# A change to a kernel

A Trainium2 kernel in raw Bass. Each change is traced through the code before it is run; then its result is given, and at the end why.

## The inputs

From the reference program:

~~~python
kernel_name = 'mk_gnn_preln_d4_gnn_r8_9b9afd'
~~~

The reference program's inputs, by name, type and shape:

~~~text
x: float32 [1250, 512]
src: int32 [20000]
dst: int32 [20000]
L0_gnn_W_l: float32 [512, 512]
L0_gnn_b_l: float32 [512]
L0_gnn_W_r: float32 [512, 512]
L0_gnn_gamma: float32 [512]
L0_gnn_beta: float32 [512]
L1_gnn_norm1_g: float32 [512]
L1_gnn_norm1_b: float32 [512]
L1_gnn_norm2_g: float32 [512]
L1_gnn_norm2_b: float32 [512]
L1_gnn_W_conv: float32 [512, 512]
L1_gnn_b_conv: float32 [512]
L1_gnn_Wq: float32 [512, 512]
L1_gnn_Wk: float32 [512, 512]
L1_gnn_Wv: float32 [512, 512]
L1_gnn_Wo: float32 [512, 512]
L1_gnn_proj: float32 [256, 64]
L2_gnn_Ws: float32 [8, 512, 64]
L2_gnn_Wb: float32 [8, 64]
L2_gnn_a_w: float32 [8, 128]
L2_gnn_a_b: float32 [8]
L3_gnn_W: float32 [512, 1536]
~~~

## The kernel

This version passes the check below. Parts that the changes do not touch are left out, as marked.

~~~python
from contextlib import ExitStack
import concourse.bass as bass
from concourse import mybir
ALU = mybir.AluOpType
ACT = mybir.ActivationFunctionType
AX = mybir.AxisListType.X
F32, BF16, F16 = mybir.dt.float32, mybir.dt.bfloat16, mybir.dt.float16
I32, I16 = mybir.dt.int32, mybir.dt.int16
RMAX = bass.bass_isa.ReduceOp.max
N, E, D = 1250, 20000, 512
TILES, ROWS = 10, 125
KD = D // 128
CHUNK = 125
CHUNKS = E // CHUNK
PER = 4
PARTS = CHUNKS // PER
BODY = 6
STEPS = (CHUNKS + BODY - 1) // BODY
PADDED = CHUNKS + 2 * BODY
H, DH = 8, 64
VA = DH + 1
NPERF, MPERF = 256, 256
PB = NPERF // 128
# ... lines 24 to 29 stand in the diff
HEAD_HALF = 5
LEAD = 16
RINGS = 5
ROWS3 = 3
UP = 2.0 ** 15
TOP16 = 2.0 ** 14
LEAST = 2.0 ** -20
LOWEST = -2.0 ** 120
CAP = 2.0 ** 40
QUAD = 4
BARRED = 2.0 ** 100
HINT = 2.0 ** -25
FLOOR = -18.0
PIECES = ((0, 512), (512, 1024), (1024, N))
SIZE = {F32: 4, I32: 4, BF16: 2, F16: 2, I16: 2}
def wide_matmul(pe, ps, rows, lhsT, rhs, start, stop):
    for lo, hi in ((0, 512), (512, 1024), (1024, N)):
        mm = pe.matmul(ps[0:rows, lo:hi], lhsT, rhs[:, lo:hi], start=start, stop=stop, skip_group_check=True)
    return mm
def block_at(ps, rows, t):
    at = 512 * (t // 4) + ROWS * (t % 4)
    return ps[0:rows, at:at + ROWS]
def blocks_out(copy, dst, ps, rows):
    banks = ps[0:rows, :].rearrange("p (b c) -> p b c", b=3)
    copy(dst[:, 0:1000].rearrange("p (b c) -> p b c", b=2), banks[:, 0:2, 0:500])
    return copy(dst[:, 1000:N], banks[:, 2, 0:250])
def gnn_program(nc, a, out, layers=4):
    ctx = ExitStack()
    with ctx:
        def sb(name, shape, dt=F32):
            return ctx.enter_context(nc.sbuf_tensor(name, shape, dt))
        def sem(name):
            return ctx.enter_context(nc.semaphore(name))
        rows_kept = nc.dram_tensor("rows_kept", (2 * H, N), F32).ap()
        shift_kept = nc.dram_tensor("shift_kept", (H, 3 * N), BF16).ap()
        x_nm = sb("x_nm", [128, TILES, D])
        cnt = sb("cnt", [128, TILES, N], I16)
        cntT = sb("cntT", [128, TILES, N], I16)
        ident = sb("ident", [128, 128])
        ident_bf = sb("ident_bf", [128, 128], BF16)
        sel = sb("sel", [3 * TILES, TILES, 128], BF16)
        parts = sb("parts", [128, 3, TILES], BF16)
        split_rest = sb("split_rest", [128, TILES])
        sel_w = sb("sel_w", [128, 128], BF16)
        ident_neg = sb("ident_neg", [128, 128], BF16)
        wa = sb("wa", [128, KD, 2 * H])
        c16 = sb("c16", [128, 2 * H])
        c_col = sb("c_col", [2 * H, 1])
        w_row = sb("w_row", [3 * TILES, ROWS], BF16)
        b_max = sb("b_max", [128, 2, TILES])
        lift = sb("lift", [128, 2, TILES])
        hint_c = sb("hint_c", [128, 1])
        barred_c = sb("barred_c", [128, 1])
        bar_c = sb("bar_c", [128, 1])
        zero_bf = sb("zero_bf", [1, 512], BF16)
        deg_col = sb("deg_col", [128, TILES])
        row_sb = sb("row_sb", [3 * TILES, ROWS], BF16)
        bn6 = sb("bn6", [128, TILES, 6])
        mv = sb("mv", [128, TILES, 2])
        rstd = sb("rstd", [128, TILES])
        nbias = sb("nbias", [128, TILES])
        vec = sb("vec", [128, 8, KD])
        bl_c, ga0_c, be0_c, g1_c, b1_c, g2_c, b2_c, bc_c = [vec[:, i, :] for i in range(8)]
        bns = sb("bns", [128, KD, 3, 6])
        bnv = sb("bnv", [128, KD, 2])
        scl = sb("scl", [128, KD])
        shf = sb("shf", [128, KD])
        scl1 = sb("scl1", [128, KD])
        shf1 = sb("shf1", [128, KD])
        bounds_i = sb("bounds_i", [1, 2 * TILES + 2], I32)
        var_eps = sb("var_eps", [128, TILES])
        root = sb("root", [128, TILES])
        half_c = sb("half_c", [128, 2])
        keps_c = sb("keps_c", [128, 1])
        proj_nat = sb("proj_nat", [128, PB, 2 * DH])
# ... lines 105 to 117 left out
        mcol = sb("mcol", [128, TILES])
# ... lines 119 to 126 left out
        head_sum = sb("head_sum", [128, 2, HEAD_HALF, DH])
# ... lines 128 to 147 left out
        rdeg_b = region(11250, [N])
        pos_b = region(12500, [N])
        h_pair = [region(2560 * i, [TILES, D], F16) for i in range(2)]
        G = 13750
        h32 = [[region(G + o + 512 * i, [D]) for i in range(n)] for o, n in ((4760, TILES), (2048, HEAD_HALF))]
# ... lines 153 to 217 left out
        def log_tile(t):
            if t == TILES - 1:
                return log_last
            return (cnt, cntT)[t // HEAD_HALF][:, :, :].rearrange("p t n -> p (t n)").bitcast(F32)[:, N * (t % HEAD_HALF):N * (t % HEAD_HALF) + N]
        psW = [ctx.enter_context(nc.psum_tensor(f"wide{i}", [128, 1536], F32)) for i in range(2)]
        small = ctx.enter_context(nc.psum_tensor("small", [128, 1024], F32))
        psS = [small[:, 0:512], small[:, 512:1024]]
        def turn_ps(l, t):
            return psS[t % 2] if l in (0, 3) else psW[t % 2][:, 1024:1536]
        LN_PARTS = (((0, TILES),), ((0, HEAD_HALF), (HEAD_HALF, TILES)), ((0, HEAD_HALF), (HEAD_HALF, TILES)), ((0, TILES),))
# ... lines 228 to 232 left out
        def bank(i):
            if i in (2, 3):
                return psS[i - 2]
# ... lines 236 to 244 left out
        def acc_view(ps):
            return ps[0:ROWS, 0:1024].rearrange("p (u c) -> p u c", u=2)[:, :, 0:HEAD_HALF * VA].rearrange(
                "p u (t d) -> p u t d", d=VA)
        names = """w_gat_in x_in edges_in vec_in w_in wv_in wo_in edge_steps edge_turns
            consts_set hot0_made hot1_made hot2_made hot3_made hot4_made hot5_made
            hot0_free hot1_free hot2_free hot3_free hot4_free hot5_free tile_counted counts_f32 mask_made big_set counts_turning
            counts_turn_read deg_split deg_turned deg_row_out deg_wide ln_ready h_made h_turned hT_made
# ... lines 252 to 261 left out
        S = {n: sem(n) for n in names}
# ... lines 263 to 276 left out
        def split_cols(eng, done, dst, rest, src):
            part = [dst[:, i, :] if len(dst.shape) == 3 else dst[:, :, i, :] for i in range(3)]
            done(eng.tensor_copy(part[0], src))
            done(eng.tensor_tensor(rest, src, part[0], ALU.subtract))
            done(eng.tensor_copy(part[1], rest))
            return eng.tensor_tensor(part[2], rest, part[1], ALU.subtract)
        def shift_of(eng, done, h):
            s, w = (lift[0:ROWS, i, :] for i in range(2))
# ... lines 285 to 293 left out
            split_cols(eng, done, parts[0:ROWS, :, :], split_rest[0:ROWS, :], w).then_inc(S["shift_made"], 1)
        def has_big_count(eng):
            return eng.value_load(bounds_i[0:1, 2 * TILES + 1:2 * TILES + 2], min_val=0, max_val=1)
        @block.sync
        def _(sp):
# ... lines 299 to 339 left out
            for h in range(H):
# ... lines 341 to 343 left out
                if h >= 1:
                    sp.wait_ge(S["masked2"], TILES * (h - 1) + HEAD_HALF)
                shift_in(h, "shift_lo_in", 0, HEAD_HALF)
# ... lines 347 to 360 left out
                shift_in(h, "shift_hi_in", HEAD_HALF, TILES)
# ... lines 362 to 449 left out
        def _(act):
# ... lines 451 to 456 left out
            def turned_counts(t, r):
# ... lines 458 to 460 left out
                src = psS[n % 2][0:ROWS, 0:(hi - lo) * ROWS].rearrange("p (b c) -> p b c", b=hi - lo)
# ... lines 462 to 467 left out
            def scale_y():
                for lo, hi, blocks in ((0, 2, 2), (2, HEAD_HALF, KD), (HEAD_HALF, TILES, KD)):
# ... lines 470 to 473 left out
            def upper_part(l, t):
                act.wait_ge(S["h_made"], TILES * l + t + 1)
                act.mul(h_pair[0][0:ROWS, t, :], h32[l][t % len(h32[l])][0:ROWS, :], HS).then_inc(S["h1_made"], 1)
# ... lines 477 to 481 left out
            for t in range(TILES):
# ... lines 483 to 485 left out
                copy(cnt_f[t % 3][0:ROWS, :], psW[t % 2][0:ROWS, 0:N], accum_out=deg_col[0:ROWS, t:t + 1]).then_inc(S["counts_f32"], 1)
# ... lines 487 to 521 left out
            def widen(l, big=None):
                act.wait_ge(S["counts_turn_read"], 3 * TILES - 2)
                for k in range(KD):
                    for j in BY_ACT:
# ... lines 526 to 532 left out
                        if l == 0 and n == HEAD_HALF:
                            act.wait_ge(S["deg_turned"], 1)
                            copy(row_sb[:, :], psS[0][0:3 * TILES, 0:ROWS]).then_inc(S["deg_row_out"], 1)
                    if big is None:
                        act.wait_ge(S["big_set"], 1)
# ... lines 538 to 615 left out
            if layers >= 3:
# ... lines 617 to 635 left out
                for half in range(2):
                    act.wait_ge(S["rows_full"], half + 1)
                    nodes = slice(half * HEAD_HALF * ROWS, (half + 1) * HEAD_HALF * ROWS)
# ... lines 639 to 663 left out
            if layers >= 4:
# ... lines 665 to 667 left out
                def turned_up(t):
                    act.wait_ge(S["h_turned"], TILES * 3 + t + 1)
                    act.mul(hT_hi[:, :, t * ROWS:(t + 1) * ROWS], turn_ps(3, t)[:, 0:KD * ROWS].rearrange("p (k c) -> p k c", k=KD),
                            HS).then_inc(S["h1_made"], 1)
# ... lines 672 to 701 left out
                    if n >= 6 and n % 2 == 0:
                        pair = (n - 6) // 2
                        act.wait_ge(S["pv3_full"], pair + 1)
                        after(act, "folded3", pair - 1)
                        copy(o_sum[pair % 2], small[:, 0:2 * ROWS]).then_inc(S["o3_out"], 1)
                    if 2 <= n < H * TILES + 2:
                        upper(n - 2)
                    if n < H * TILES:
                        act.wait_ge(S["max3_made"], n + 1)
                        row = row3[n % ROWS3][0:ROWS, :]
                        act.activation(row, row, ACT.Exp, bias=neg_max[0:ROWS, n % TILES:n % TILES + 1], scale=unit[0:ROWS, 0:1],
                                       accum_out=den3[0:ROWS, n:n + 1]).then_inc(S["exp3_made"], 1)
                    if n == 0:
                        projected_up(2 * KD - 1)
            phase_end(act, 3)
        @block.vector
        def _(dve):
            done = Order(dve, S["dve_done"])
            tt, ts, stt = dve.tensor_tensor, dve.tensor_scalar, dve.scalar_tensor_tensor
            def take_wait():
                dve.sem_inc(S["waits_taken"], 1)
            def x_stats(t):
                return dve.bn_stats(bn6[0:ROWS, t, :], x_nm[0:ROWS, t, :])
            for t in range(TILES + 1):
                dve.memset(edge[:, t:t + 1], float(ROWS * t))
            done(dve.memset(e_col[:, :, CHUNKS:PADDED, 0], -1.0))
            dve.wait_ge(S["edges_in"], 32)
            dve.tensor_copy(e_f[0:PARTS, :, :], e_raw[0:PARTS, :, :]).then_inc(S["edge_steps"], 1)
            dve.wait_ge(S["edge_steps"], 1)
            own = e_f[0:PARTS, 0, :].rearrange("p (g e) -> p g e", g=PER)
            dve.tensor_reduce(chunk_most[0:PARTS, :], own, AX, ALU.max)
            done(dve.tensor_reduce(chunk_least[0:PARTS, :], own, AX, ALU.min))
            shape = [PARTS, PER, TILES]
            edges = [edge[0:PARTS, i:i + TILES].unsqueeze(1).to_broadcast(shape) for i in range(2)]
            tt(within[0][0:PARTS, :, :], chunk_most[0:PARTS, :].unsqueeze(2).to_broadcast(shape), edges[0], ALU.is_ge)
            done(tt(within[1][0:PARTS, :, :], chunk_least[0:PARTS, :].unsqueeze(2).to_broadcast(shape), edges[1], ALU.is_lt))
            tt(within[0][0:PARTS, :, :], within[0][0:PARTS, :, :], within[1][0:PARTS, :, :], ALU.mult).then_inc(S["edge_steps"], 1)
            dve.wait_ge(S["edge_turns"], 1)
            dve.wait_ge(S["consts_set"], 3)
            done(tt(ordered[0:TILES, :, :], psS[1][0:TILES, 0:CHUNKS].unsqueeze(1).to_broadcast([TILES, 2, CHUNKS]), order[0:TILES, :, :], ALU.mult))
            done(dve.tensor_reduce(ends2[0:TILES, :], ordered[0:TILES, :, :], AX, ALU.max))
            first_c, n_steps, width, last_c = (span2[0:TILES, i:i + 1] for i in range(4))
            ts(first_c, ends2[0:TILES, 1:2], -1.0, float(CHUNKS), ALU.mult, ALU.add)
            done(ts(last_c, ends2[0:TILES, 0:1], 1.0, -1.0, ALU.max, ALU.add))
            done(tt(first_c, first_c, last_c, ALU.min))
            done(tt(width, last_c, first_c, ALU.subtract))
            done(ts(passed[0:TILES, :], steps_at[0:TILES, :], width, None, ALU.is_le))
            done(dve.tensor_reduce(n_steps, passed[0:TILES, :], AX, ALU.add))
            ts(n_steps, n_steps, 1.0, 2.0, ALU.add, ALU.max).then_inc(S["edge_steps"], 1)
            dve.wait_ge(S["edge_turns"], 2)
            src = psS[0][0:ROWS, 0:2 * CHUNKS].rearrange("e (s g p) -> e s p g", s=2, g=PER)
            for s in range(2):
                c = dve.tensor_copy(e_col[0:ROWS, s, 0:CHUNKS, 0].rearrange("e (p g) -> e p g", g=PER), src[:, s, :, :])
            c.then_inc(S["edge_steps"], 1)
            dve.wait_ge(S["edge_turns"], 3)
            dve.tensor_copy(bounds_i[:, 0:2 * TILES + 1], psS[1][0:1, 256:256 + 2 * TILES + 1]).then_inc(S["edge_steps"], 1)
            dve.wait_ge(S["edge_steps"], 5)
            roots = [0]
            def rsqrt_begin(var, rows, lo, hi):
                ts(var_eps[0:rows, lo:hi], var, EPS, None, ALU.add).then_inc(S["var_ready"], 1)
                roots[0] += 1
            def rsqrt_end(dst, rows, lo, hi):
                dve.wait_ge(S["root_out"], roots[0])
                done(dve.reciprocal(dst, root[0:rows, lo:hi]))
            def ln_begin(lo, hi):
                for t in range(lo, hi):
                    s = dve.bn_aggr(mv[0:ROWS, t, :], bn6[0:ROWS, t, :])
                done(s)
                rsqrt_begin(mv[0:ROWS, lo:hi, 1], ROWS, lo, hi)
            def ln_end(lo, hi):
                rsqrt_end(rstd[0:ROWS, lo:hi], ROWS, lo, hi)
                stt(nbias[0:ROWS, lo:hi], mv[0:ROWS, lo:hi, 0], -1.0, rstd[0:ROWS, lo:hi], ALU.mult, ALU.mult).then_inc(S["ln_ready"], 1)
            for g in range(BODY):
                dve.sem_inc(S[f"hot{g}_free"], BODY)
            most_n = BODY * TILES * STEPS
# ... lines 777 to 787 stand in the diff
                    ln_begin(0, TILES)
                if t == HEAD_HALF + 2:
                    ln_end(0, TILES)
                first = dve.value_load(bounds_i[0:1, t:t + 1], min_val=0, max_val=CHUNKS - 1)
                end = dve.value_load(bounds_i[0:1, TILES + 1 + t:TILES + 2 + t], min_val=1, max_val=most_n)
                with dve.Fori(start, end, BODY) as n:
                    c = nc.s_assert_within(n - start + first, 0, PADDED - BODY,
                                           skip_runtime_bounds_check_because="a tile's last step begins at a chunk below CHUNKS + BODY")
                    for g in range(BODY):
                        dve.wait_ge(S[f"hot{g}_free"], n + BODY)
                        ts(hot_src[0:ROWS, g, :], iota_h[0:ROWS, :], e_col[0:ROWS, 1, c + g, :], None, ALU.is_equal)
                        ts(hot_dst[0:ROWS, g, 0:ROWS], iota_h[0:ROWS, t * ROWS:(t + 1) * ROWS],
                           e_col[0:ROWS, 0, c + g, :], None, ALU.is_equal).then_inc(S[f"hot{g}_made"], BODY)
                start = end
            def turned_tile(l, t):
                dve.wait_ge(S["h_turned"], TILES * l + t + 1)
                dve.tensor_copy(hT[:, :, t * ROWS:(t + 1) * ROWS],
                                turn_ps(l, t)[:, 0:KD * ROWS].rearrange("p (k c) -> p k c", k=KD)).then_inc(S["hT_made"], 1)
            def lower_part(l, t):
                dve.wait_ge(S["h1_made"], TILES * l + t + 1)
                stt(h_pair[1][0:ROWS, t, :], h32[l][t % len(h32[l])][0:ROWS, :], HS, h_pair[0][0:ROWS, t, :], ALU.mult, ALU.subtract).then_inc(S["h_split"], 1)
            def counts_of_block(l, k, big):
                with dve.If(big > 0):
                    for j in range(TILES):
                        dve.wait_ge(S["lo_wide"], TILES * (l * KD + k) + j + 1)
                        tt(cntT_16[l][QUAD][0:ROWS, :], cntT[0:ROWS, j, :], cntT_16[l][QUAD][0:ROWS, :], ALU.subtract).then_inc(S["lo_made"], 1)
                dve.wait_ge(S["agg_full"], l * KD + k + 1)
            def bn_over_nodes(src, ready, gamma, beta, s_out, b_out):
                for f in range(KD):
                    ready(f)
                    for c, (lo, hi) in enumerate(((0, 512), (512, 1024), (1024, N))):
                        s = dve.bn_stats(bns[:, f, c, :], src[:, f, lo:hi])
                done(s)
                for f in range(KD):
                    s = dve.bn_aggr(bnv[:, f, :], bns[:, f, :, :].rearrange("p c s -> p (c s)"))
                done(s)
                rsqrt_begin(bnv[:, :, 1], 128, 0, KD)
                rsqrt_end(s_out[:, :], 128, 0, KD)
                done(tt(s_out[:, :], s_out[:, :], gamma, ALU.mult))
                done(tt(b_out[:, :], bnv[:, :, 0], s_out[:, :], ALU.mult))
                return tt(b_out[:, :], beta, b_out[:, :], ALU.subtract)
            def log_parts(t):
                own, pair = ln_row[t % 2 if t < TILES - 1 else 2][0:ROWS, :], none_row[t % 2][0:ROWS, :]
                dve.wait_ge(S["ln_made"], t + 1)
                dve.wait_ge(S["none_made"], t + 1)
                after(dve, "lo_made2", t if t >= 8 else 0)
                tt(ln_hi[0:ROWS, t, :], own, pair, ALU.min).then_inc(S["hi_made"], 1)
                dve.wait_ge(S["hi_made"], t + 1)
                stt(ln_lo[0:ROWS, t, :], ln_hi[0:ROWS, t, :], FLOOR, own, ALU.max, ALU.subtract).then_inc(S["lo_made2"], 1)
            def add_back(base, relu):
                l = base // TILES + 1
                dve.wait_ge(S["y_stats"], l)
                for f in range(2, KD):
                    ts(yT[:, f, 0:2 * ROWS], yT[:, f, 0:2 * ROWS], scl[:, f:f + 1], shf[:, f:f + 1], ALU.mult, ALU.add).then_inc(S["y_started"], 1)
                if relu:
                    dve.wait_ge(S["x_plus_h"], TILES)
                for t in range(TILES):
                    dve.wait_ge(S["z_turned"], base + t + 1)
                    x, z = x_nm[0:ROWS, t, :], psS[t % 2][0:ROWS, :]
                    (stt(x, z, 0.0, x, ALU.max, ALU.add) if relu else tt(x, x, z, ALU.add)).then_inc(S["x_updated"], 1)
                    if t == HEAD_HALF + 1:
                        ln_end(0, HEAD_HALF)
                    if t >= 1:
                        dve.wait_ge(S["x_updated"], base + t)
                        s = x_stats(t - 1)
                    if t == HEAD_HALF:
                        done(s)
                        ln_begin(0, HEAD_HALF)
                    if t >= HEAD_HALF + 2:
                        turned_tile(l, t - HEAD_HALF - 2)
                dve.wait_ge(S["x_updated"], base + TILES)
                done(x_stats(TILES - 1))
                ln_begin(HEAD_HALF, TILES)
                ln_end(HEAD_HALF, TILES)
                early = TILES - HEAD_HALF - 2
                for t in range(early if l == 1 else 0):
                    lower_part(l, t)
                for t in range(early, TILES):
                    turned_tile(l, t)
                    if l == 1:
                        lower_part(l, t)
            def sums(h, signal, steps):
                dve.wait_ge(S[signal], steps)
                acc = acc_view(small)
                rd = rden[0:ROWS, :]
                rd2 = rd.rearrange("p (u t) -> p u t", u=2)
                done(ts(rd2, acc[:, :, :, DH], TINY, None, ALU.max))
                done(dve.reciprocal(rd, rd))
                done(tt(head_sum[0:ROWS, :, :, :], acc[:, :, :, 0:DH], rd2.unsqueeze(3).to_broadcast([ROWS, 2, HEAD_HALF, DH]), ALU.mult))
                xs = x_nm[0:ROWS, :, :].rearrange("p t (h d) -> p t h d", h=H)[:, :, h, :]
                tt(xs, xs, head_sum[0:ROWS, :, :, :].rearrange("p u t d -> p (u t) d"), ALU.add).then_inc(S["acc_read"], 1)
# ... lines 879 to 896 stand in the diff
                counts_of_block(0, k, big)
                tt(aggT[:, k, :], psW[k % 2][:, 0:N], rdeg_b, ALU.mult).then_inc(S["agg_taken"], 1)
# ... lines 899 to 904 stand in the diff
            if layers >= 2:
                dve.memset(v_perf[:, :, :, DH:VA], 1.0)
                def half_norms(r):
                    dve.wait_ge(S["diag_full"], 2 - r)
                    dve.tensor_copy((qdiag, kdiag)[r][:, :, :].rearrange("p (g par) b -> p g par b", par=2),
                                    psW[1][:, 1280:1280 + 2 * H].rearrange("p (g b par) -> p g par b", b=PB, par=2)).then_inc(S["diag_out"], 1)
                def key_most(heads):
                    for n, h in enumerate(heads):
                        dve.wait_ge(S["uk_full"], heads[0] + n + 1)
                        dve.tensor_reduce(kmax[:, h:h + 1], bank(h), AX, ALU.max).then_inc(S["uk_max"], 1)
                def key_bias(i):
                    half = slice(H // 2 * i, H // 2 * i + H // 2)
                    dve.wait_ge(S["kmax_all"], i + 1)
                    stt(kbias[:, half, :], kdiag[:, half, :], -1.0, kmaxa[:, half].unsqueeze(2).to_broadcast([128, H // 2, PB]),
                        ALU.mult, ALU.subtract).then_inc(S["kbias_set"], 1)
                def key_features(h):
                    dve.wait_ge(S["kf_exp"], h + 1)
                    ts(kf[:, h, :], kf[:, h, :], MPERF ** -0.5, KEPS, ALU.mult, ALU.add).then_inc(S["kf_made"], 1)
                def query_bias(h):
                    dve.wait_ge(S["uq_full"], h + 1)
                    done(dve.tensor_reduce(qmax[:, h, :], bank(h).rearrange("p (b m) -> p b m", b=PB), AX, ALU.max))
                    stt(qbias[:, h, :], qdiag[:, h, :], -1.0, qmax[:, h, :], ALU.mult, ALU.subtract).then_inc(S["uq_max"], 1)
                def key_values(g):
                    dve.wait_ge(S["kv_full"], g + 1)
                    dve.tensor_copy(kv_perf[:, 2 * g:2 * g + 2, :, :], pair_view(bank((7, 6, 0, 1)[g]))).then_inc(S["kv_out"], 1)
                def attended(g):
                    dve.wait_ge(S["at_full"], g + 1)
                    at = pair_view(bank(2 + g % 2))
                    inv = pz[:, 2 * g:2 * g + 2, :]
                    done(ts(inv, at[:, :, :, DH], KEPS, None, ALU.add))
                    done(dve.reciprocal(inv, inv))
                    for b in range(PB):
                        m = tt(attn[:, b, 2 * DH * g:2 * DH * g + 2 * DH].rearrange("p (h d) -> p h d", h=2), at[:, :, b, 0:DH],
                               inv[:, :, b].unsqueeze(2).to_broadcast([128, 2, DH]), ALU.mult)
                    m.then_inc(S["at_out"], 1)
                half_norms(1)
                dve.wait_ge(S["diag_out"], 1)
                key_most(range(0, 4))
                key_bias(0)
                for h in range(4):
                    key_features(h)
                def value_rows(b):
                    dve.wait_ge(S["v_full"], b + 1)
                    dve.tensor_copy(v_perf[:, b, :, 0:DH], bank((5, 3)[b]).rearrange("p (h d) -> p h d", h=H)).then_inc(S["v_out"], 1)
                value_rows(0)
                half_norms(0)
                dve.wait_ge(S["diag_out"], 2)
                key_most((4, 6, 5, 7))
                query_bias(0)
                key_bias(1)
                for h in range(4, 8):
                    key_features(h)
                    if h < 6:
                        query_bias(h - 3)
                value_rows(1)
                query_bias(3)
                query_bias(4)
                query_bias(5)
                key_values(0)
                key_values(1)
                query_bias(6)
                query_bias(7)
                key_values(2)
                key_values(3)
                for g in range(4):
                    attended(g)
                bn_over_nodes(hT, lambda f: dve.wait_ge(S["hT_made"], TILES * 2), g1_c, b1_c, scl1, shf1)
                phase_end(dve, 1)
                def score_weights(r):
                    own, half = slice(H * r, H * r + H), a_rows[:, :, DH * r:DH * r + DH]
                    for k in range(KD):
                        done(tt(prod, w_gat[:, k, :, :], half, ALU.mult))
                        done(dve.tensor_reduce(wa[:, k, own], prod, AX, ALU.add))
                    done(tt(prod, wb_row, half, ALU.mult))
                    return dve.tensor_reduce(c16[:, own], prod, AX, ALU.add)
                for f in range(KD):
                    tt(hT[:, f, 0:NPERF], hT[:, f, 0:NPERF], oT[:, f, :], ALU.add)
                    done(ts(hT[:, f, NPERF:N], hT[:, f, NPERF:N], oT[:, f, NPERF - 1:NPERF], None, ALU.add))
                for k in range(KD):
                    if k == 1:
# ... lines 985 to 987 left out
                        done(tt(c16[:, 0:H], c16[:, 0:H], ab_row, ALU.add))
# ... lines 989 to 991 left out
                    stt(aggT[:, k, :], psW[k % 2][:, 0:N], scl1[:, k:k + 1], rdeg_b, ALU.mult, ALU.mult).then_inc(S["agg_taken"], 1)
                    dve.wait_ge(S["agg_taken"], KD + k + 1)
                    stt(aggT[:, k, :], pos_b, shf1[:, k:k + 1], aggT[:, k, :], ALU.mult, ALU.add).then_inc(S["agg_read"], 1)
                def add_conv(f):
# ... lines 996 to 998 left out
                    done(tt(yT[:, f, :], yT[:, f, :], hT[:, f, :], ALU.add))
                bn_over_nodes(yT, add_conv, g2_c, b2_c, scl, shf).then_inc(S["y_stats"], 1)
                add_back(TILES, False)
            if layers >= 3:
                def values(t):
                    dve.wait_ge(S["wx_full"], t + 1)
                    tt(v_gat[0:ROWS, t, :, 0:DH], psS[t % 2][0:ROWS, :].rearrange("p (h d) -> p h d", h=H), wb_row[0:ROWS, :, :],
# ... lines 1006 to 1023 left out
                ts(b08[0:ROWS, :, :], cols[:, H:2 * H, :], 0.8, None, ALU.mult)
                ts(b02[0:ROWS, :, :], cols[:, H:2 * H, :], 0.2, None, ALU.mult).then_inc(S["cols_out"], 1)
# ... lines 1026 to 1032 left out
                def largest_weight(i):
                    dve.wait_ge(S["w_in"], 16 * (5 + 3))
                    dve.tensor_reduce(w_most[:, i:i + 1], (w_v, w_k, w_q)[i].rearrange("p k n -> p (k n)"), AX, ALU.max,
# ... lines 1036 to 1041 left out
                def set_fit():
                    dve.wait_ge(S["w_spread"], 1)
                    done(ts(w_all[:, :], w_all[:, :], float(D), LEAST, ALU.mult, ALU.max))
                    done(dve.reciprocal(fit[:, :], w_all[:, :]))
                    done(ts(fit[:, :], fit[:, :], TOP16, None, ALU.mult))
                    ts(stretch[:, :], fit[:, :], float(D), None, ALU.mult).then_inc(S["fit_set"], 1)
                    dve.wait_ge(S["fit_set"], 1)
                    done(tt(unit[:, 3:4], fit[:, 1:2], fit[:, 2:3], ALU.mult))
                    done(ts(unit[:, 1:2], unit[:, 3:4], DH ** 0.5, None, ALU.mult))
                    done(dve.reciprocal(unit[:, 0:1], unit[:, 1:2]))
                    done(ts(unit[:, 2:3], unit[:, 0:1], -1.0, None, ALU.mult))
                    done(ts(unit[:, 3:4], fit[:, 0:1], UP, None, ALU.mult))
# ... lines 1054 to 1059 left out
                for n in range(H * TILES):
# ... lines 1061 to 1063 left out
                    tt(row, psW[0][0:ROWS, 0:N], row, ALU.add).then_inc(S["z2_made"], 1)
# ... lines 1065 to 1068 left out
                    if n >= H * TILES - TILES:
# ... lines 1070 to 1072 left out
                        if t > HEAD_HALF:
                            dve.wait_ge(S["log_set"], t)
                        tt(log_tile(t)[0:ROWS, :], ln_hi[0:ROWS, t, :], ln_lo[0:ROWS, t, :], ALU.subtract).then_inc(S["log_set"], 1)
# ... lines 1076 to 1088 left out
            if layers >= 4:
                rsqrt_begin(mv[0:ROWS, :, 1], ROWS, 0, TILES)
                ln_end(0, TILES)
                def turned_low(t):
                    dve.wait_ge(S["h1_made"], TILES * 2 + t + 1)
                    own = slice(t * ROWS, (t + 1) * ROWS)
                    stt(hT_lo[:, :, own], turn_ps(3, t)[:, 0:KD * ROWS].rearrange("p (k c) -> p k c", k=KD), HS, hT_hi[:, :, own],
                        ALU.mult, ALU.subtract).then_inc(S["hT_made"], 1)
                def scaled_logs(t):
                    dve.wait_ge(S["log_set"], t + 1)
                    return ts(log_tile(t)[0:ROWS, :], log_tile(t)[0:ROWS, :], unit[0:ROWS, 1:2], LOWEST, ALU.mult, ALU.max)
# ... lines 1100 to 1112 left out
                for n in range(2 * KD - 1):
                    projected_low(n)
                    for t in ((2 * n, 2 * n + 1) if n < HEAD_HALF else ()):
# ... lines 1116 to 1124 left out
                def add_quad(q):
                    dve.wait_ge(S["folded3"], 2 * q + 2)
                    rd = den3[0:ROWS, QUAD * q:QUAD * q + QUAD]
                    done(ts(rd, rd, 0.5, unit[0:ROWS, 3:4], ALU.max, ALU.mult))
                    done(dve.reciprocal(rd, rd))
# ... lines 1130 to 1136 left out
                for n in range(H * TILES + 2):
                    if n < H * TILES:
# ... lines 1139 to 1142 left out
                        dve.tensor_tensor_reduce(row3[n % ROWS3][0:ROWS, :], psW[0][0:ROWS, 0:N], log_tile(t)[0:ROWS, :], 1.0, LOWEST,
                                                 ALU.add, ALU.max, mcol[0:ROWS, t:t + 1]).then_inc(S["score3_read"], 1)
                        dve.wait_ge(S["score3_read"], n + 1)
                        ts(neg_max[0:ROWS, t:t + 1], mcol[0:ROWS, t:t + 1], unit[0:ROWS, 2:3], CAP, ALU.mult, ALU.min).then_inc(S["max3_made"], 1)
# ... lines 1147 to 1149 left out
                        add_quad((n - 9) // QUAD)
                    if 2 <= n < H * TILES + 2:
                        lower(n - 2)
                add_quad(H * TILES // QUAD - 1)
            phase_end(dve, 3)
        @block.tensor
        def _(pe):
            def turn(dst, src, k):
                return pe.transpose(dst, src, ident[0:k, 0:k])
            def turn_parts(ps, src):
                return pe.matmul(ps[0:3 * TILES, 0:ROWS], src.rearrange("p r t -> p (r t)"), ident_bf[0:ROWS, 0:ROWS], start=True, stop=True)
            pe.wait_ge(S["consts_set"], 1)
            pe.wait_ge(S["edge_steps"], 2)
            for g in range(PER):
                m = turn(psS[1][0:TILES, PARTS * g:PARTS * g + PARTS], within[0][0:PARTS, g, :], PARTS)
            m.then_inc(S["edge_turns"], 1)
            for s in range(2):
                for g in range(PER):
                    at = CHUNKS * s + PARTS * g
                    m = turn(psS[0][0:CHUNK, at:at + PARTS], e_f[0:PARTS, s, g * CHUNK:(g + 1) * CHUNK], PARTS)
            m.then_inc(S["edge_turns"], 1)
            def turn_weights(*groups):
                for n in groups:
                    if n >= 6:
                        pe.wait_ge(S["w_turn_read"], n - 5)
                    w = w_nat[n // KD]
                    for o in range(KD):
                        at = 512 * (n // 2 % 3) + 128 * o
                        m = turn(psW[n % 2][:, at:at + 128], w[:, o, 128 * (n % KD):128 * (n % KD) + 128], 128)
                    m.then_inc(S["w_turned"], 1)
            pe.wait_ge(S["w_in"], 32)
            turn_weights(0, 1)
            pe.wait_ge(S["edge_steps"], 3)
            pe.matmul(psS[1][0:1, 256:256 + TILES], span2[0:TILES, 0:1], ident[0:TILES, 0:TILES], start=True, stop=True)
            pe.matmul(psS[1][0:1, 256 + TILES:257 + 2 * TILES], span2[0:TILES, 1:2], below[0:TILES, :], start=True, stop=True).then_inc(S["edge_turns"], 1)
            turn_weights(*range(2, 2 * KD))
            pe.wait_ge(S["w_turn_read"], 2 * KD)
            pe.wait_ge(S["edge_steps"], 5)
            most_n = BODY * TILES * STEPS
            ends = [0]
            def turn_counts(t, r):
                lo, hi = ((0, 4), (4, 8), (8, 10))[r]
                n = 3 * t + r
                pe.wait_ge(S["counts_f32"], t + 1)
                if n >= 2:
                    pe.wait_ge(S["counts_turn_read"], n - 1)
                for j in range(lo, hi):
                    m = turn(psS[n % 2][0:ROWS, (j - lo) * ROWS:(j - lo + 1) * ROWS], cnt_f[t % 3][0:ROWS, j * ROWS:(j + 1) * ROWS], ROWS)
                m.then_inc(S["counts_turning"], 1)
            def count_group(t, n, first):
                for g in range(BODY):
                    pe.wait_ge(S[f"hot{g}_made"], n + BODY)
                    wide_matmul(pe, psW[t % 2], ROWS, hot_dst[0:ROWS, g, 0:ROWS], hot_src[0:ROWS, g, :],
                                first and g == 0, False).then_inc(S[f"hot{g}_free"], BODY)
            for t in range(TILES):
                if t >= 2:
                    pe.wait_ge(S["mask_made"], t - 1)
                count_group(t, ends[t], True)
                for r in range(2 if t >= 1 else 0):
                    turn_counts(t - 1, r)
                ends.append(pe.value_load(bounds_i[0:1, TILES + 1 + t:TILES + 2 + t], min_val=1, max_val=most_n))
                with pe.Fori(ends[t] + BODY, ends[t + 1], BODY) as n:
                    count_group(t, n, False)
                for lo in (0, 512, 1024):
                    m = pe.matmul(psW[t % 2][0:ROWS, lo:lo + 2], zero_bf[:, 0:ROWS], zero_bf[:, 0:2], start=False, stop=True, skip_group_check=True)
                m.then_inc(S["tile_counted"], 1)
                if t >= 1:
                    turn_counts(t - 1, 2)
            for r in range(3):
                turn_counts(TILES - 1, r)
            def spread(ps, row, signal):
                for t in range(TILES):
                    m = pe.matmul(block_at(ps, 128, t), sel[:, t, :], row, start=True, stop=True)
                m.then_inc(signal, 1)
# ... lines 1224 to 1229 stand in the diff
            def turn_h(l, *tiles):
                for t in tiles:
                    pe.wait_ge(S["h_made"], TILES * l + t + 1)
                    if t >= 2:
                        pe.wait_ge(S["hT_made"], TILES * l + t - 1)
                    src = h32[l][t % len(h32[l])] if l < 2 else (h_gat, h_nm)[l - 2][:, t, :]
                    for k in range(KD):
                        m = turn(turn_ps(l, t)[:, k * ROWS:(k + 1) * ROWS], src[0:ROWS, 128 * k:128 * k + 128], ROWS)
                    m.then_inc(S["h_turned"], 1)
            def close(ps):
                for lo in (0, 512, 1024):
                    mm = pe.matmul(ps[:, lo:lo + 2], zero_bf[:, 0:128], zero_bf[:, 0:2], start=False, stop=True, skip_group_check=True)
                return mm
            def aggregate(l, big=None):
                def tile(k, j, counts, start):
                    for part in h_pair:
                        m = wide_matmul(pe, psW[k % 2], 128, part[0:ROWS, j, 128 * k:128 * k + 128], counts[0:ROWS, :],
                                        start and part is h_pair[0], False)
                    return m
                if l == 1:
                    pe.wait_ge(S["h_split"], TILES * 2)
                for k in range(KD):
                    if k >= 2:
                        pe.wait_ge(S["agg_taken"], l * KD + k - 1)
                    for j in range(TILES):
                        signal, count = widened(l, k, j)
                        pe.wait_ge(S[signal], count)
                        if l == 0 and k == 0:
                            pe.wait_ge(S["h_split"], j + 1)
                        tile(k, j, cntT_16[l][(TILES * (l * KD + k) + j) % QUAD], j == 0).then_inc(S["cT_used"], 1)
                        if l == 0 and k == 0 and j == HEAD_HALF:
                            degrees()
                        if l == 0 and k == 1:
                            turn_h(0, j)
                    if big is None:
                        pe.wait_ge(S["big_set"], 1)
                        big = has_big_count(pe)
                    with pe.If(big > 0):
                        for j in range(TILES):
                            pe.wait_ge(S["lo_made"], TILES * (l * KD + k) + j + 1)
                            tile(k, j, cntT_16[l][QUAD], False).then_inc(S["lo_used"], 1)
                    close(psW[k % 2]).then_inc(S["agg_full"], 1)
                return big
            def turn_back(base):
                for t in range(TILES):
                    if t in (0, 2, HEAD_HALF):
                        pe.wait_ge(S["y_scaled"], base + {0: 2, 2: 2 + KD, HEAD_HALF: 2 + 2 * KD}[t])
                    if t == 0:
                        pe.wait_ge(S["y_started"], 2 * (base // TILES + 1))
                    if t >= 2:
                        pe.wait_ge(S["x_updated"], base + t - 1)
                    for k in range(KD):
                        m = turn(psS[t % 2][0:ROWS, 128 * k:128 * k + 128], yT[:, k, t * ROWS:(t + 1) * ROWS], 128)
                    m.then_inc(S["z_turned"], 1)
                    if base == 0 and t == 3:
                        pe.wait_ge(S["vec_in"], 16 * 10)
                        for b in range(PB):
                            m = turn(psW[1][:, 1024 + 128 * b:1024 + 128 * b + 128], proj_nat[:, b, :], 128)
                        m.then_inc(S["proj_turned"], 1)
                    if t == HEAD_HALF + 2 and base == 0:
                        pe.wait_ge(S["proj_out"], 1)
                    if t >= HEAD_HALF + 2:
                        turn_h(base // TILES + 1, t - HEAD_HALF - 2)
            pe.wait_ge(S["mask_made"], TILES - 1)
            big = aggregate(0)
            for f in range(KD):
                pe.wait_ge(*((S["y_out"], f - 1) if f >= 2 else (S["agg_taken"], KD - 1 + f)))
                for k in range(2 * KD):
                    w, r = ((w_b, hT), (w_a, aggT))[k // KD]
                    if f == 0 and k == KD:
                        pe.wait_ge(S["agg_taken"], KD)
                    m = wide_matmul(pe, psW[f % 2], 128, w[:, k % KD, 128 * f:128 * f + 128], r[:, k % KD, :], k == 0, k == 2 * KD - 1)
                m.then_inc(S["y_full"], 1)
            turn_back(0)
            if layers >= 2:
# ... lines 1305 to 1342 left out
                def turn_queries(h):
                    pe.wait_ge(S["qf_exp"], h + 1)
                    for mb in range(PB):
                        for b in range(PB):
                            m = turn(bank(h)[:, NPERF * mb + 128 * b:NPERF * mb + 128 * b + 128],
# ... lines 1348 to 1361 left out
                def turn_attended(k):
# ... lines 1363 to 1365 left out
                    for b in range(PB):
                        m = turn(bank(4 + k % 2)[:, 128 * b:128 * b + 128], attn[:, b, 128 * k:128 * k + 128], 128)
# ... lines 1368 to 1447 left out
            if layers >= 3:
# ... lines 1449 to 1451 left out
                def shift_turn(h):
                    pe.wait_ge(S["shift_made"], h + 1)
                    pe.matmul(shift_ps(h), parts[0:ROWS, :, :].rearrange("p r t -> p (r t)"), ident_bf[0:ROWS, 0:ROWS],
# ... lines 1455 to 1460 left out
                def head_rows(t):
                    if t >= 2:
                        pe.wait_ge(S["wx_out"], t - 1)
                    for k in range(KD):
                        m = pe.matmul(psS[t % 2][0:ROWS, :], hT[:, k, t * ROWS:(t + 1) * ROWS],
                                      w_gat[:, k, :, :].rearrange("p h d -> p (h d)"), start=(k == 0), stop=(k == KD - 1))
                    m.then_inc(S["wx_full"], 1)
                pe.wait_ge(S["hT_made"], TILES * 2 + HEAD_HALF)
                score_rows(0)
                turn_h(2, *range(HEAD_HALF, TILES))
# ... lines 1471 to 1474 left out
                for t in range(TILES):
                    head_rows(t)
                    if t == 0:
                        pe.wait_ge(S["rows_out"], 2)
                        for i in range(TILES):
                            m = turn(psW[1][0:ROWS, 2 * H * i:2 * H * i + 2 * H], tb_rows[0:2 * H, i * ROWS:(i + 1) * ROWS], 2 * H)
# ... lines 1481 to 1483 left out
                def barred(n):
                    h, t = divmod(n, TILES)
                    if t % HEAD_HALF == 0:
# ... lines 1487 to 1506 left out
                def turn_out(h):
                    pe.wait_ge(S["acc2_out"], 3 * (h + 1))
                    after(pe, "acc_read", h)
                    for t in range(TILES):
                        m = turn(acc_view(small)[:, t // HEAD_HALF, t % HEAD_HALF, :], o_rows[0:VA, t * ROWS:(t + 1) * ROWS], VA)
# ... lines 1512 to 1532 left out
            if layers >= 4:
# ... lines 1534 to 1568 left out
                def turn_tile(n):
# ... lines 1570 to 1572 left out
                    for j in range(8):
                        m = turn(block_at(psW[1], ROWS, j), row[0:ROWS, j * ROWS:(j + 1) * ROWS], ROWS)
                    m.then_inc(S["turned3a"], 1)
                    after(pe, "lo3b", n)
                    for j in range(8, TILES):
                        m = turn(block_at(psW[1], ROWS, j), row[0:ROWS, j * ROWS:(j + 1) * ROWS], ROWS)
# ... lines 1579 to 1636 left out
~~~

## The check

Each version is built for the chip and then run in the instruction-level simulator with its race detector on. The run must end, and the outputs must be finite and agree with the reference within bounds. A version can fail by a data race, a semaphore race, a deadlock, NaN or inf, wrong values, a read of memory that it has not written, or a refusal by the build. The simulator fills memory that was never written with NaN and refuses most reads of bytes that still belong to an earlier tile.

## Change 1, to the kernel above

~~~diff
--- before.py
+++ after.py
@@ -24,6 +24,7 @@
 EPS, KEPS = 1e-5, 1e-6
 NEG = -1e30
 HS = 2048.0
+MOST_DEG = 32768.0
 SCALED = 1.0 / (HS * 512.0)
 EXACT16 = 2048.0
 TINY = 1e-30
@@ -777,11 +778,10 @@
             start = 0
             dve.wait_ge(S["consts_set"], 4)
             for t in range(TILES):
-                if t == 1:
+                if t == 2:
                     dve.wait_ge(S["x_in"], 32)
-                if 1 <= t <= HEAD_HALF:
-                    x_stats(2 * t - 2)
-                    s = x_stats(2 * t - 1)
+                for i in {2: (0, 1, 2), 3: (3, 4, 5), 4: (6, 7), 5: (8, 9)}.get(t, ()):
+                    s = x_stats(i)
                 if t == HEAD_HALF:
                     done(s)
                 if t == HEAD_HALF + 1:
@@ -879,18 +879,21 @@
             for t in range(TILES):
                 lower_part(0, t)
             dve.wait_ge(S["counts_f32"], TILES)
-            split_cols(dve, done, parts[0:ROWS, :, :], split_rest[0:ROWS, :], deg_col[0:ROWS, :]).then_inc(S["deg_split"], 1)
+            deg, over, has = deg_col[0:ROWS, :], lift[0:ROWS, 0, :], lift[0:ROWS, 1, :]
+            done(dve.tensor_reduce(mcol[0:ROWS, 0:1], deg, AX, ALU.max))
+            done(ts(over, deg, 1.0, None, ALU.max))
+            done(ts(has, deg, 1.0, 1.0 / HS, ALU.min, ALU.mult))
+            done(dve.reciprocal(over, over))
+            done(tt(has, has, over, ALU.mult))
+            split_cols(dve, done, parts[0:ROWS, :, :], split_rest[0:ROWS, :], has).then_inc(S["deg_split"], 1)
             done(ts(mask[0:ROWS, TILES - 1, :], cnt_f[(TILES - 1) % 3][0:ROWS, :], 0.0, BARRED, ALU.is_equal, ALU.mult))
+            dve.wait_ge(S["deg_row_out"], 1)
+            most = mcol[0:1, 1:2]
+            done(dve.tensor_reduce(most, psS[0][0:1, 256:256 + ROWS], AX, ALU.max))
+            done(ts(most, most, EXACT16, None, ALU.is_gt))
+            done(dve.tensor_copy(bounds_i[:, 2 * TILES + 1:2 * TILES + 2], most))
             dve.wait_ge(S["deg_wide"], 1)
-            done(blocks_out(dve.tensor_copy, pos_b, psW[1], 128))
-            most = mcol[0:1, 0:1]
-            done(dve.tensor_reduce(most, pos_b[0:1, :], AX, ALU.max))
-            done(ts(most, most, EXACT16, None, ALU.is_gt))
-            dve.tensor_copy(bounds_i[:, 2 * TILES + 1:2 * TILES + 2], most).then_inc(S["big_set"], 1)
-            done(ts(rdeg_b, pos_b, 1.0, None, ALU.max))
-            done(dve.reciprocal(rdeg_b, rdeg_b))
-            done(ts(rdeg_b, rdeg_b, 1.0 / HS, None, ALU.mult))
-            done(ts(pos_b, pos_b, 1.0, None, ALU.min))
+            blocks_out(dve.tensor_copy, rdeg_b, psW[1], 128).then_inc(S["big_set"], 1)
             dve.wait_ge(S["big_set"], 1)
             big = has_big_count(dve)
             for k in range(KD):
@@ -899,6 +902,8 @@
                 if k == 0:
                     for t in range(TILES):
                         turned_tile(0, t)
+                if k == 1:
+                    done(ts(pos_b, rdeg_b, MOST_DEG * HS, 1.0, ALU.mult, ALU.min))
             dve.wait_ge(S["vec_in"], 16 * 10)
             bn_over_nodes(yT, lambda f: dve.wait_ge(S["y_out"], f + 1), ga0_c, be0_c, scl, shf).then_inc(S["y_stats"], 1)
             add_back(0, True)
@@ -1224,6 +1229,7 @@
             def degrees():
                 pe.wait_ge(S["consts_set"], 5)
                 pe.wait_ge(S["deg_split"], 1)
+                turn(psS[0][0:1, 256:256 + ROWS], mcol[0:ROWS, 0:1], ROWS)
                 turn_parts(psS[0], parts[0:ROWS, :, :]).then_inc(S["deg_turned"], 1)
                 pe.wait_ge(S["deg_row_out"], 1)
                 spread(psW[1], row_sb[:, :], S["deg_wide"])
~~~

### Trace

1. The hunks in order.
 - A new constant, `MOST_DEG = 32768.0`.
 - The DVE counting loop: the `x_in` wait moves from t=1 to t=2, and the ten `x_stats` calls are spread differently (`x_nm`, `bn6`).
 - The DVE degree part: `mcol`, both halves of `lift`, `parts`, `split_rest`; a new wait on `deg_row_out`; a new read of `psS[0][0:1, 256:381]`; the flag goes to `bounds_i`; `rdeg_b` is copied straight from `psW[1]` with the `big_set` increment.
 - `pos_b` is now computed at k==1 of the layer 0 aggregation.
 - PE `degrees()`: one extra transpose of `mcol` column 0 into `psS[0]`.

2. `x_stats` distribution. t=2 gives 0, 1, 2; t=3 gives 3, 4, 5; t=4 gives 6, 7; t=5 gives 8, 9. That is each of the ten tiles once. At t=2 `dve.wait_ge(S["x_in"], 32)` stands before the first of them. At t=5, which is HEAD_HALF, `done(s)` takes the instruction of tile 9, and `ln_begin(0, TILES)` runs at t=6. The first read of `x_nm` comes later than before, and every `bn6` row is written before `bn_aggr`. Nothing is left open.

3. New operands on DVE. `deg_col` is [125, 10] fp32, complete after `counts_f32 >= TILES`. `mcol[0:ROWS, 0:1]` is [125, 1]. `over` and `has` are the two [125, 10] halves of `lift`, which is its own `sb` tensor. `over = max(deg, 1)` and `has = min(deg, 1)/2048`; each writer is wrapped in `done`, as are `reciprocal` and the product, before `split_cols` reads `has`. The Trainium skill's VectorE page says the pipeline flush does not make a same-engine read-after-write safe; the `done` waits cover each link here.

4. Arithmetic. The old `rdeg_b` was 1/(2048·max(deg,1)); the new one is the same for deg ≥ 1 and 0 for deg = 0. With deg = 0 the aggregated sum is zero, so `aggT` is 0 either way. Splitting a value of about 2^-11 to 2^-26 into three bf16 parts keeps about 24 bits, and bf16 has fp32's exponent range, so the third part does not underflow. The selection matmul adds the three parts. Precision stays near fp32.

5. Is `pos_b` still 0 or 1? `MOST_DEG * HS` is 2^26. For deg = 1 the product is 32768; for deg = 20000, the largest possible with E = 20000, it is 1.64. The minimum with 1.0 gives 1. For deg = 0 it is 0. Correct at both ends.

6. PE transpose. `turn(psS[0][0:1, 256:256 + ROWS], mcol[0:ROWS, 0:1], ROWS)` takes 125 partitions by 1 column against a 125 by 125 fp32 identity and writes 1 by 125 fp32, 500 bytes at byte 1024 of a 2048-byte bank. It stands after `deg_split >= 1`, whose increment comes after the `done` on the `mcol` reduction. The operand is written in time.

7. Does `turn_parts`, with `start=True` in the same bank, destroy columns 256 to 380? It writes `[0:30, 0:125]`. The Trainium skill's PSUM page states that `first_mm` clears bits, not data, and nothing accumulates onto those columns afterwards. The row survives for the DVE read.

8. Can the PE overwrite `psS[0]` while an earlier turned-count block is still being read? Turn n = 28 (t=9, r=1) last used `psS[0]`, columns 0 to 499, for blocks 4 to 7 of `cntT`. `degrees()` runs after tile j=5 is multiplied, which first waits for tile 5 to be widened, and tile 5 comes from that n=28 block. The widening lines 526 to 532 are left out in part; the shown dependency through the data already orders that read ahead of the old write to the same bank, and one instruction reads both column ranges.

9. The read on DVE. `dve.wait_ge(S["deg_row_out"], 1)` is met by the ACT copy of `psS[0]`, which itself waited for `deg_turned`, the increment on the PE matmul after the transpose. The skill's TensorE page says matmuls complete in program order, so the transpose has landed. ACT's access to the bank has ended too, so no ACT and DVE collision arises in it.

10. Who touches `psS[0]` next? `turn_ps(0, t)` is `psS[t % 2]`, and `turn_h(0, j)` runs only for k == 1. Before that, at the end of k=0, `big is None` makes the PE wait for `big_set >= 1`. That increment now sits on the last copy of `blocks_out`, after the `done` on the reduction. Tiles 6 to 9 of k=0 write `psW[0]` and `spread` writes `psW[1]`, other banks. The new read is fenced from both sides.

11. The increment `big_set` formerly sat on the `bounds_i` write. Now `done(dve.tensor_copy(bounds_i[...], most))` completes first, then `blocks_out(...).then_inc(S["big_set"], 1)`. PE, ACT and DVE all read the flag after `big_set`. The count is still one increment. The flag comes from row 0 of the transposed per-partition maxima, so it is the maximum over all 1250 nodes against 2048, as before. `most` is `mcol[0:1, 1:2]`, apart from column 0.

12. `blocks_out` has two copies and only the second carries the increment. Both run on the strict FIFO DVE queue: banks 0 and 1, then bank 2 of `psW[1]`. The PE's k=1 writes to `psW[1]` follow `big_set`. DVE reads `rdeg_b` after its own `big_set` wait. The 1250 columns are all written: 1000 plus 250.

13. Does the new DVE wait form a cycle? `deg_row_out` is raised by ACT at n == HEAD_HALF once `deg_turned` is up, which needs `deg_split`, already issued by DVE. The PE waited for the same `deg_row_out` before `deg_wide`, and DVE already waited for `deg_wide`. No new dependency reaches back to DVE work placed after the wait; the tile 9 mask is issued before it.

14. `pos_b` timing. Its region at 12500 was written after `deg_wide` before; it is now written later, after the k=1 `agg_taken` instruction and before layer 1. The printed reader is the layer 1 `stt(aggT, pos_b, ...)` on DVE, with `done` between. Its input `rdeg_b` is only read in between. The region map is left out in part, yet the bytes were already reserved for `pos_b` over this span. `rdeg_b` is written under the same `deg_wide` wait as before.

15. Weighing. No fault was found. The riskiest new access is the DVE reduction from `psS[0][0:1, 256:381]`, between the ACT copy and the layer 0 `turn_h` writes; `deg_row_out` opens it and `big_set` closes it. The forecast is that the version passes.

Verdict before the run: it passes the check (chance of passing: 90 in 100).

### Result

The version passed the check. It also gave the right result on a Trainium2 chip.

## Why change 1 passed

A near version failed with a data race:

~~~text
PsumBankConflict: PSUM bank conflict (core 0): PE WRITE(wide1) and the earlier DVE READ(wide1) both use PSUM bank 3, partitions 0-31, and nothing orders them: the earlier instruction is DVE instruction #437 and engine PE is only synchronized with DVE instructions through #436.
Prior Instruction I-3724 : DVE TensorCopy wait:S[deg_wide]>=1 out=[dt.float32@arena_set+11250:[[31808, 128], [1, 1000]]] in=[dt.float32@wide1_set:[[1536, 128], [512, 2], [1, 500]]] 
[cut]
~~~

From that version to this one:

~~~diff
--- before.py
+++ after.py
@@ -892,7 +892,7 @@
             done(dve.tensor_reduce(most, psS[0][0:1, 256:256 + ROWS], AX, ALU.max))
             done(ts(most, most, EXACT16, None, ALU.is_gt))
-            dve.tensor_copy(bounds_i[:, 2 * TILES + 1:2 * TILES + 2], most).then_inc(S["big_set"], 1)
+            done(dve.tensor_copy(bounds_i[:, 2 * TILES + 1:2 * TILES + 2], most))
             dve.wait_ge(S["deg_wide"], 1)
-            done(blocks_out(dve.tensor_copy, rdeg_b, psW[1], 128))
+            blocks_out(dve.tensor_copy, rdeg_b, psW[1], 128).then_inc(S["big_set"], 1)
             dve.wait_ge(S["big_set"], 1)
             big = has_big_count(dve)
~~~

The place that could most easily break is DVE's read of the spread row in `psW[1]`. PE overwrites that tensor with `tile(1, j, ...)` of layer 0. Its wait between `spread` and those matmuls that covers the read is `pe.wait_ge(S["big_set"], 1)`, at the end of k=0.

In this version, `blocks_out(dve.tensor_copy, rdeg_b, psW[1], 128).then_inc(S["big_set"], 1)` puts the increment on the last of the two copies. Once `big_set` is 1, DVE has finished with all three banks. The flag in `bounds_i` is safe as well, because its write is wrapped in `done` before those copies.

The near version put the increment on the `bounds_i` copy, ahead of `blocks_out`. Its message shows PE synchronized only through DVE #436, likely that flag copy. DVE #437 is the [1000]-column copy from `wide1` to `rdeg_b`, and nothing orders it before PE's write in bank 3. The kernel before the change had the flag increment too, but there `done(blocks_out(dve.tensor_copy, pos_b, psW[1], 128))` came before it.

The rule is that a reader's completion must be behind the semaphore that lets PE reuse its bank. It comes from the message, and the Trainium skill's PSUM page agrees: guard by bank and quadrant.

The trace in hindsight. The forecast was right. Step 12 decided it, with step 11: the increment sits on the last `blocks_out` copy, and "The PE's k=1 writes to `psW[1]` follow `big_set`". Step 15 named the `psS[0]` reduction as the riskiest access; the near run's conflict was in `wide1`, which step 12 had covered. Step 8 rested partly on the left-out widening lines, and step 14 on the left-out region map. The simulator pass settles both doubts for the checker, and the chip run gave the right result.

To carry over. When a copy out of PSUM is moved or its `done` dropped, check that the semaphore PE waits on before reusing that bank is raised only once the last such copy is complete, for instance by that copy or by a later compute instruction of the same engine, not by an earlier instruction that merely produced the flag.
